# A change to a kernel

A Trainium2 kernel in raw Bass. Each change is traced through the code before it is run; then its result is given, and at the end why.

## The inputs

From the reference program:

~~~python
kernel_name = 'mk_gps_d1_gnn_r8_9b73bc'
~~~

The reference program's inputs, by name, type and shape:

~~~text
x: float32 [1250, 512]
src: int32 [21250]
dst: int32 [21250]
L0_gnn_gate_W: float32 [512, 4]
L0_gnn_gate_b: float32 [4]
L0_gnn_Wl: float32 [4, 2, 512, 512]
L0_gnn_bl: float32 [4, 2, 512]
L0_gnn_Wr: float32 [4, 2, 512, 512]
L0_mix_w_qkv: float32 [512, 1536]
L0_mix_w_out: float32 [512, 512]
L0_mix_b_out: float32 [512]
L0_ffn_gate_w: float32 [16, 512]
L0_ffn_expert_bias: float32 [16]
L0_ffn_shared_gate_up: float32 [1024, 512]
L0_ffn_shared_down: float32 [512, 512]
L0_ffn_expert_gate_up: float32 [16, 1024, 512]
L0_ffn_expert_down: float32 [16, 512, 512]
~~~

## The kernel

This version passes the check below. Parts that the changes do not touch are left out, as marked.

~~~python
import math
from contextlib import ExitStack
import concourse.bass as bass
from concourse import mybir
from concourse.alu_op_type import AluOpType as ALU
F32, F32R, BF16 = mybir.dt.float32, mybir.dt.float32r, mybir.dt.bfloat16
I16, I32, U32 = mybir.dt.int16, mybir.dt.int32, mybir.dt.uint32
ACT = mybir.ActivationFunctionType
AX = mybir.AxisListType
P = 128
N, D, E = 1250, 512, 21250
NT = math.ceil(N / P)
NP = NT * P
LAST = N - (NT - 1) * P
KD = D // P
CHUNKS = [(0, 428), (428, 426), (854, 426)]
EPS = 1e-5
ET = math.ceil(E / P)
EFULL = E // P
# ... lines 20 to 29 stand in the diff
NE, TOPK, FF = 16, 3, 512
GU = 2 * FF
# ... lines 32 to 38 left out
def program(nc, x, src, dst, gate_w, gate_b, wl, bl, wr, w_qkv, w_out, b_out, ffn_gate, ffn_bias,
# ... lines 40 to 42 left out
    def at(name, shape, dtype, offset):
        return nc.alloc_sbuf_tensor_at(name, shape, dtype, offset=base + offset)
    size = {F32: 4, F32R: 4, BF16: 2, I16: 2, I32: 4, U32: 4}
    place = [0]
    def here(name, shape, dtype):
        n = size[dtype]
        for s in shape[1:]:
            n *= s
        t = at(name, shape, dtype, place[0])
        place[0] += (n + 31) // 32 * 32
        assert base + place[0] <= nc.sbuf_usable_end, (name, place[0])
        return t
    ident = here("ident", [P, P], F32)
    ones_row = here("ones_row", [1, P], F32)
    valid = here("valid", [P, NT], F32)
    coef = here("coef", [P, NT, GE], F32)
    inv_nat = here("inv_nat", [P, NT], F32)
    stats = here("stats", [P, NT, 6], F32)
# ... lines 61 to 82 stand in the diff
    bo = here("bo", [1, D], F32)
    gw = here("gw", [P, KD, GE], F32)
    b1_rows = here("b1_rows", [GE * KD, P], F32)
    gb = here("gb", [P, GE], F32)
# ... lines 87 to 91 left out
    io8 = here("io8", [P, 8], F32)
    eq = here("eq", [P, NT, 2, GE], F32)
# ... lines 94 to 103 stand in the diff
    e_mm = here("e_mm", [P, 2, 2], F32)
    win = here("win", [NW, 2], F32)
# ... lines 106 to 127 stand in the diff
    xg = here("xg", [P, ROW], F32)
    xt = [here(f"xt{s}", [P, KD, P], F32R) for s in "HL"]
# ... lines 130 to 137 left out
    slot = here("slot", [P, 1], F32)
# ... lines 139 to 141 left out
    XR = here("XR", [P, NT, ROW], F32)
# ... lines 143 to 166 left out
    B = [ctx.enter_context(nc.psum_tensor(f"B{i}", [P, 512], F32)) for i in range(8)]
# ... lines 168 to 170 left out
    ready = {n: sem(n) for n in (
        "x_in", "edge_fill", "edge_in", "wqkv_in", "small_in", "consts", "chain", "pool_chain",
# ... lines 173 to 186 stand in the diff
    raw_in = [sem(f"raw_in{i}") for i in range(WB // RB)]
    S = ready
    block = ctx.enter_context(nc.Block())
    def cols(n):
        return slice(n * P, (n + 1) * P)
    def wait_first(eng, name, value):
        eng.wait_ge(S[name], value)
        eng.sem_inc(S["waited"], 1)
    def bank4(b):
        return B[b][:, :].rearrange("p (k n) -> p k n", k=KD)
# ... lines 197 to 208 left out
    def _(sp):
        sp.wait_ge(S["x_in"], 1)
        sp.dma_start(X[:, 0:NT - 1, :], x[0:(NT - 1) * P, :].rearrange("(t p) d -> p t d", p=P)).then_inc(S["x_in"], 16)
        sp.dma_start(X[0:LAST, NT - 1, :], x[(NT - 1) * P:N, :]).then_inc(S["x_in"], 16)
        sp.wait_ge(S["edge_fill"], 1)
        for k, t in enumerate((dst, src)):
            sp.dma_start(e_raw[:, 0, k, :], t[0:P * P].rearrange("(t p) -> t p", p=P)).then_inc(S["edge_in"], 16)
            sp.dma_start(e_raw[0:EFULL - P, 1, k, :],
                         t[P * P:EFULL * P].rearrange("(t p) -> t p", p=P)).then_inc(S["edge_in"], 16)
# ... lines 218 to 233 stand in the diff
        sp.dma_start(fg_raw[:, :], ffn_gate).then_inc(S["f_small"], 16)
        sp.dma_start(fb[:, :], ffn_bias.partition_broadcast(P)).then_inc(S["f_small"], 16)
        sp.dma_start(out[0:(NT - 1) * P, :].rearrange("(t p) d -> p t d", p=P), X[:, 0:NT - 1, :]).then_inc(S["f_filled"], 16)
        sp.dma_start(out[(NT - 1) * P:N, :], X[0:LAST, NT - 1, :]).then_inc(S["f_filled"], 16)
        sp.wait_ge(S["f_consts"], 1)
        sp.dma_start(out[DUMP:DUMP + P, :], zero_row[:, :]).then_inc(S["f_filled"], 16)
        per = 8
# ... lines 241 to 252 left out
    def _(pool):
        done = [0]
        def link(ins):
            done[0] += 1
            ins.then_inc(S["pool_chain"], 1)
            pool.wait_ge(S["pool_chain"], done[0])
        imprecise = dict(allow_small_or_imprecise_dtypes=True)
        link(pool.memset(X[96:P, NT - 1, :], 0.0))
        pool.sem_inc(S["x_in"], 1)
# ... lines 262 to 267 stand in the diff
        link(pool.memset(valid[:, :], 1.0))
        link(pool.affine_select(out=valid[:, :], in_=valid[:, :], compare_op=ALU.is_ge, fill=0.0,
                                base=N - 1, pattern=[[-P, NT]], channel_multiplier=-1))
        pool.iota(iota_key[:, :].rearrange("p (a w) -> p a w", a=NT), pattern=[[KEY, NT], [1, WIN]], base=0,
# ... lines 272 to 292 left out
        pool.wait_ge(S["bounds_out"], 1)
        for h in range(HP):
# ... lines 295 to 308 stand in the diff
        pool.sem_inc(S["f_consts"], 1)
        link(pool.memset(XR[:, :, D:ROW], 0.0))
# ... lines 311 to 317 left out
        link(pool.affine_select(out=upper[:, :], in_=upper[:, :], compare_op=ALU.is_gt, fill=0.0,
                                base=0, pattern=[[1, P]], channel_multiplier=-1))
# ... lines 320 to 337 left out
        def tile():
            g = pool.snap(tile_no, min_val=0, max_val=TILES - 1)
            pool.wait_ge(S["xt_tpe"], g + 1)
            pool.wait_ge(S["xg_read"], g + 1)
            pool.dma_start(xg[:, :], slots[bass.ds(g * P + P, P), :]).then_inc(S["xg_in"], 16)
# ... lines 343 to 353 stand in the diff
            with pool.Fori(0, n):
                tile()
        add_rows(pool.snap(tile_no, min_val=NT + NE, max_val=TILES))
    @block.scalar
    def _(act):
# ... lines 359 to 361 left out
        for i in range(NT):
            act.wait_ge(S["xt_pe"], i + 1)
            act.activation(XT[:, :, cols(i)], B[i % 2][:, :].rearrange("p (k n) -> p k n", k=KD),
# ... lines 365 to 376 stand in the diff
                act.wait_ge(S["q_done"], 11 + i)
            else:
                act.wait_ge(S["k_done"], i - 1)
            act.activation(expo[i % 2][:, :], B[2 + i % 2][:, :], ACT.Exp).then_inc(S["k_exp"], 1)
# ... lines 381 to 405 stand in the diff
        for i in range(NT):
            act.wait_ge(S["f_tpe"], i + 1)
            act.activation(xft[i % 2][:, :, :], B[i % 2][:, :].rearrange("p (k n) -> p k n", k=KD),
                           ACT.Copy).then_inc(S["f_tdone"], 1)
# ... lines 410 to 412 left out
        def prep_h(n, q, par):
            act.wait_ge(S["prep_pe"], n + 1)
            dest = GUW[0][:, par, :, cols(q)] if q < GU // P else DNW[0][:, par, :, cols(q - GU // P)]
            act.activation(dest, bank4(6 + q % 2), ACT.Copy).then_inc(S["prep_h"], 1)
        for q in range(WB):
            prep_h(q, q, 0)
        def xt_high(n):
# ... lines 420 to 431 stand in the diff
            par = None if e is None else (e + 1) & 1
            def blocks(lo):
                if first:
                    for q in range(lo, lo + 3):
                        wait_first(act, "prep_pe", e * WB + (WB + q + 1))
                        if q < GU // P:
                            dest = GUW[0][:, bass.ds(par, 1), :, cols(q)]
                        else:
                            dest = DNW[0][:, bass.ds(par, 1), :, cols(q - GU // P)]
# ... lines 441 to 454 left out
        rows(act.snap(tile_no, min_val=NT + NE, max_val=TILES))
    @block.vector
    def _(dve):
        done = [0]
        def link(ins):
            done[0] += 1
            ins.then_inc(S["chain"], 1)
            dve.wait_ge(S["chain"], done[0])
# ... lines 463 to 506 left out
        link(dve.tensor_scalar(lohi[:, 2:3], lohi[:, 1:2], -1.0, 256.0, ALU.mult, ALU.add))
        link(dve.tensor_scalar(lohi[:, 2:3], lohi[:, 2:3], float(ET - 1), None, ALU.min))
        link(dve.tensor_scalar(lohi[:, 3:4], lohi[:, 2:3], float(VISITS), None, ALU.add))
# ... lines 510 to 516 stand in the diff
        dve.wait_ge(S["mix_setup"], 1)
        link(dve.tensor_copy(b1[:, :], B[7][:, 0:GE * KD]))
        link(dve.tensor_tensor(lg[:, :, 0:GE], B[6][:, 0:NT * GE].rearrange("p (t e) -> p t e", e=GE),
# ... lines 520 to 523 left out
        dve.sem_inc(S["ex_max"], 1)
# ... lines 525 to 529 left out
        for i in range(NT):
            last = dve.max(top8[:, i, :], lg[:, i, :])
        link(last)
        for i in range(NT):
            last = dve.max_index(idx8[:, i, :], top8[:, i, :], lg[:, i, :])
# ... lines 535 to 538 left out
        link(dve.tensor_tensor(eq[:, :, 0, :], eq[:, :, 0, :], eq[:, :, 1, :], ALU.add))
        link(dve.tensor_tensor(coef[:, :, :], eq[:, :, 0, :], lg[:, :, 0:GE], ALU.mult))
        def feature(n, dest, e_tile, bank, exp_sem, done_sem):
# ... lines 542 to 552 stand in the diff
            for r in (slice(0, 64), slice(64, P)):
                dve.tensor_copy(KVB[r, h, r], b[r, r])
                last = dve.tensor_copy(KSB[r, h, r], b[r, P:P + 1].to_broadcast([64, 64]))
# ... lines 556 to 625 stand in the diff
        dve.tensor_copy(fgT[:, :, :], B[2][:, 0:KD * NE].rearrange("p (k e) -> p k e", e=NE)).then_inc(S["fgt_done"], 1)
        dve.wait_ge(S["f_small"], 32)
        dve.wait_ge(S["f_aff"], 1)
        link(dve.tensor_tensor(score[:, :, :], aff[:, :, :], fb[:, :].unsqueeze(1).to_broadcast([P, NT, NE]), ALU.add))
        for i in range(NT):
            last = dve.max(f8[:, i, :], score[:, i, :])
        link(last)
        for i in range(NT):
            last = dve.max_index(f8i[:, i, :], f8[:, i, :], score[:, i, :])
# ... lines 635 to 656 left out
        counts = B[4][:, NT * NE:(NT + 1) * NE]
# ... lines 658 to 686 left out
        dve.sem_inc(S["ht_l"], 1)
# ... lines 688 to 702 left out
            dve.sem_inc(S["meta_done"], 1)
# ... lines 704 to 708 left out
        def tile(e, first):
# ... lines 710 to 718 left out
            dve.wait_ge(S["sig_done"], g + 1)
            dve.tensor_tensor(ug[:, :], sig[:, :], B[0][:, :], ALU.mult).then_inc(S["t_chain"], 1)
            blocks(0)
            dve.wait_ge(S["t_chain"], g * STEPS + (STEPS))
# ... lines 723 to 730 stand in the diff
            blocks(6)
            dve.wait_ge(S["ht_h"], g + 1)
            low_part(ht[1][:, :, :], ht[0][:, :, :], bank4(3), "ht_l")
            blocks(9)
# ... lines 735 to 741 stand in the diff
        def product(bank, pairs, start=True, stop=True):
            todo = []
            for a, b in pairs:
                if isinstance(a, tuple):
                    todo += [(a[0], b[0]), (a[0], b[1]), (a[1], b[0])]
                else:
                    todo.append((a, b))
            for n, (a, b) in enumerate(todo):
                last = pe.matmul(bank, a, b, start=start and n == 0, stop=stop and n == len(todo) - 1)
            return last
# ... lines 752 to 754 left out
        for g, n in ((0, P), (1, ET - P)):
            pe.transpose(T[:, g, 0, 0:n], e_f[0:n, g, 3, :], ident[0:n, 0:n])
            pe.transpose(T[:, g, 1, 0:n], e_f[0:n, g, 1, :], ident[0:n, 0:n])
            for k in range(2):
                c = k * ET + g * P
                last = pe.matmul(B[3][0:NW, c:c + n], e_mm[0:n, g, k:k + 1].to_broadcast([n, NW]), ident[0:n, 0:n],
                                 start=True, stop=True)
        last.then_inc(S["edge_pe"], 1)
        for i in range(NT):
# ... lines 764 to 766 left out
            for k in range(KD):
                last = pe.transpose(B[i % 2][:, cols(k)], XN[:, i, cols(k)], ident[:, :])
            last.then_inc(S["xt_pe"], 1)
        pe.wait_ge(S["edge_bounds"], 1)
        for k in range(3):
            last = pe.matmul(B[4][0:1, k * NW:(k + 1) * NW], lohi[:, 2 + k:3 + k], ident[0:NW, 0:NW], start=True, stop=True)
        last.then_inc(S["edge_pe"], 1)
        pe.wait_ge(S["xt_done"], NT)
        pe.wait_ge(S["small_in"], 16 * (GE + 3))
        for i in range(NT):
# ... lines 777 to 789 stand in the diff
                pe.wait_ge(S["k_done"], i - 1)
            product(B[2 + i % 2][:, :], [(XT[:, k, cols(i)], WQKV[:, k, D:2 * D]) for k in range(KD)])\
                .then_inc(S["k_pe"], 1)
            if i >= 2:
# ... lines 794 to 803 stand in the diff
            product(B[6 + h % 2][:, 0:P + 1], [(K[:, i, cols(h)], V[:, i, h, 0:P + 1]) for i in range(NT)])\
                .then_inc(S["kv_pe"], 1)
        pe.wait_ge(S["kv_done"], HP)
        for n in range(12):
            (c, w), h = CHUNKS[n // HP], n % HP
            if n >= 2:
                pe.wait_ge(S["at_done"], n - 1)
# ... lines 811 to 866 stand in the diff
            for n in range(12):
                (c, w), j = CHUNKS[n // KD], n % KD
                pe.wait_ge(S["h_done"], e * 12 + n + 1)
                product(B[n % 2][:, 0:w], [(W4[0][:, k, cols(j)], GT[:, k, c:c + w]) for k in range(KD)]
                        + [(W4[1][:, k, cols(j)], XT[:, k, c:c + w]) for k in range(KD)]).then_inc(S["h_pe"], 1)
            pe.wait_ge(S["h_done"], e * 12 + 14)
            pe.wait_ge(w_in[2], e * 16 + 16)
            for i in range(NT):
                pe.wait_ge(S["g_done"], e * NT + i + 1)
                product(B[2 + i % 2][:, :], [(HT[:, k, cols(i)], W4[2][:, k, :]) for k in range(KD)])\
                    .then_inc(S["g_pe"], 1)
# ... lines 878 to 892 stand in the diff
        last.then_inc(S["fgt_pe"], 1)
        pe.wait_ge(S["f_xn"], NT)
        pe.wait_ge(S["fgt_done"], 1)
        for i in range(NT):
            if i >= 2:
                pe.wait_ge(S["f_lg"], i - 1)
            for k in range(KD):
                last = pe.transpose(B[i % 2][:, cols(k)], XR[:, i, cols(k)], ident[:, :])
            last.then_inc(S["f_tpe"], 1)
# ... lines 902 to 904 left out
        def weight_block(q):
            for k in range(KD):
                last = pe.transpose(B[6 + q % 2][:, cols(k)], raw[:, q, cols(k)], ident[:, :])
# ... lines 908 to 918 left out
        def transpose_rows(n):
            pe.wait_ge(S["xg_in"], n * 16)
            for k in range(KD):
                last = pe.transpose(B[2][:, cols(k)], xg[:, cols(k)], ident[:, :])
            last.then_inc(S["xt_tpe"], 1)
        transpose_rows(1)
        tile_no = pe.alloc_register("pe_tile")
        pe.reg_mov(tile_no, 0)
        previous = pe.alloc_register("pe_previous")
# ... lines 928 to 934 stand in the diff
                    last = pe.matmul(B[5][:, :], ht[a][:, k, :],
                                     DNW[b][:, bass.ds(par, 1), k, :].rearrange("p o n -> p (o n)"),
                                     start=k == 0 and n == 0, stop=k == KD - 1 and n == 2)
            last.then_inc(S["dn_pe"], 1)
        def tile(e, first):
# ... lines 940 to 950 left out
            for half, done in ((0, "gate_pe"), (1, "up_pe")):
                for k in range(KD):
                    for n, (a, b) in enumerate(((0, 0), (0, 1), (1, 0))):
                        last = pe.matmul(B[half][:, :], xt[a][:, k, :],
# ... lines 955 to 973 left out
        down(pe.snap(tile_no, min_val=NT + NE, max_val=TILES))
# ... lines 975 to 978 left out
def kernel(**inputs):
# ... lines 980 to 984 left out
    for name in _INS:
        a = np.ascontiguousarray(inputs[name])
        arrays[f"in_{name}"] = a
        args.append(nc.dram_tensor(f"in_{name}", a.shape, mybir.dt.from_np(a.dtype), kind="ExternalInput").ap())
    args.append(nc.dram_tensor("out_rows", (N + P, D), F32, kind="ExternalOutput").ap())
# ... lines 990 to 992 left out
~~~

## The check

Each version is built for the chip and then run in the instruction-level simulator with its race detector on. The run must end, and the outputs must be finite and agree with the reference within bounds. A version can fail by a data race, a semaphore race, a deadlock, NaN or inf, wrong values, a read of memory that it has not written, or a refusal by the build. The simulator fills memory that was never written with NaN and refuses most reads of bytes that still belong to an earlier tile.

## Change 1, to the kernel above

~~~diff
--- before.py
+++ after.py
@@ -20,10 +20,14 @@
 ETAIL = E - EFULL * P
 WIN = 32
 NW = NP // WIN
-VISITS = 7
+VISITS = 6
+LONG = 3 * NW
 ETP = ET + VISITS
 KEY = 1312
 WC = NT * WIN
+PAIR_AFTER_Q = {2 * p + 1: p for p in range(6)}
+PAIR_AFTER_KV = {i: 6 + i for i in range(NT)}
+PAIR_AFTER_O = {2 * q + 1: 16 + q for q in range(4)}
 GE = 4
 HP = 4
 VW = 130
@@ -61,22 +65,22 @@
     mv = here("mv", [P, NT, 2], F32)
     rstd = here("rstd", [P, 4, NT], F32)
     b1 = here("b1", [P, GE * KD], F32)
-    bounds_i = here("bounds_i", [1, 3 * NW], I32)
-    place[0] = 8192
+    bounds_i = here("bounds_i", [1, 3 * NW + 1], I32)
+    ones_r = here("ones_r", [P, 2], F32R)
+    assert place[0] <= 4096
+    place[0] = 4096
     X = here("X", [P, NT, D], F32)
     XN = here("XN", [P, NT, D], F32)
     XT = here("XT", [P, KD, NP], F32)
-    AT0 = place[0]
-    AT = here("AT", [P, NT, NP], F32)
+    AT = here("AT", [P, NT, NP], I16)
     R0 = place[0]
-    place[0] = AT0
+    XN_L = at("XN_L", [P, NT, D], F32R, 4096 + NT * D * 4)
     K = here("K", [P, NT, D], F32)
     V = here("V", [P, NT, HP, VW], F32)
-    assert place[0] <= R0
-    place[0] = R0
     QT = here("QT", [P, KD, NP], F32)
+    W0 = place[0]
     WQKV = here("WQKV", [P, KD, 3 * D], F32)
-    WO = here("WO", [P, KD, D], F32)
+    WO = at("WO", [P, KD, D], F32, W0)
     expo = [here(f"expo{i}", [P, 512], F32) for i in range(2)]
     KVB = here("KVB", [P, HP, P], F32)
     KSB = here("KSB", [P, HP, P], F32)
@@ -94,10 +98,11 @@
     keyT = here("keyT", [P, ETP], F32)
     lowT = here("lowT", [P, ETP], F32)
     iota_key = here("iota_key", [P, WC], I16)
-    iota_low = here("iota_low", [P, P], BF16)
+    iota_low = here("iota_low", [P, P], I16)
     neg_win = here("neg_win", [P, NW], F32)
-    EDGE0 = place[0]
-    place[0] = AT0
+    low1 = here("low1", [P, 2, VISITS, P], BF16)
+    key1 = here("key1", [P, 2, VISITS, WC], BF16)
+    place[0] = R0
     e_raw = here("e_raw", [P, 2, 2, P], I32)
     e_int = here("e_int", [P, 2, 2, P], I32)
     e_f = here("e_f", [P, 2, 4, P], F32)
@@ -106,22 +111,21 @@
     ok = here("ok", [NW, 3, ET], F32)
     it_t = here("it_t", [NW, 2, ET], F32)
     lohi = here("lohi", [NW, 5], F32)
-    place[0] = R0
-    low1 = here("low1", [P, ETP, P], BF16)
-    key1 = here("key1", [P, 2, VISITS, WC], BF16)
-    long1 = here("long1", [P, 2, WC], BF16)
-    assert place[0] <= EDGE0
+    row_f = here("row_f", [1, 3 * NW], F32)
+    row_d = here("row_d", [1, NW], F32)
     place[0] = R0
     GT = here("GT", [P, KD, NP], F32)
+    XN_H = at("XN_H", [P, NT, D], F32R, place[0])
     HT = here("HT", [P, KD, NP], F32)
+    place[0] += 512
     W4 = [here(f"W{n}", [P, KD, D], F32) for n in ("l1", "r1", "l2", "r2")]
-    inv_row = here("inv_row", [P, NP], F32)
     b2 = here("b2", [1, D], F32)
     t1 = [here(f"t1_{i}", [P, D], F32) for i in range(2)]
-    t2 = [here(f"t2_{i}", [P, D], F32) for i in range(2)]
-    ones_sq = here("ones_sq", [P, P], F32)
-    G = at("G", [P, NT, D], F32, 8192 + NT * D * 4)
-    place[0] = 8192 + NT * D * 4
+    GH = here("GH", [P, NT, D], F32R)
+    GL = at("GL", [P, NT, D], F32R, 4096 + NT * D * 4)
+    conv = [here(f"conv{i}", [P, NT, P], F32R) for i in range(2)]
+    conv_low = here("conv_low", [P, NT, P], F32R)
+    place[0] = 4096 + NT * D * 4
     GUW = [here(f"GUW{s}", [P, 2, KD, GU], F32R) for s in "HL"]
     DNW = [here(f"DNW{s}", [P, 2, KD, D], F32R) for s in "HL"]
     raw = here("raw", [P, WB, D], F32)
@@ -173,14 +177,14 @@
         "edge_keys", "edge_pe", "edge_bounds", "bounds_out", "xn_done", "var_done", "std_done",
         "xt_pe", "xt_done", "lg_pe", "ex_max", "ex_exp",
         "q_pe", "q_exp", "q_done", "k_pe", "k_exp", "k_done", "v_pe", "v_done", "kv_pe", "kv_done",
-        "at_pe", "at_done", "o_pe", "o_done", "mix_setup",
-        "hot_ready", "lhot_ready", "lhot_free", "low_ready", "win_pe", "win_done",
-        "deg_pe", "inv_done", "invt_pe", "invn_done", "ag_pe", "ag_done",
-        "h_pe", "h_done", "g_pe", "g_done", "e_pe", "e_scaled", "e_gated", "e_done", "e_chain",
+        "at_pe", "den_done", "at_done", "o_pe", "o_done", "mix_setup",
+        "hot_ready", "lhot_ready", "long_pe", "long_done", "at_ready", "win_pe", "win_done",
+        "xn_h", "xn_l", "conv_done", "conv_l", "ag_low_pe", "ag_pe", "ag_inv", "ag_scaled", "ag_tpe", "ag_done",
+        "h_pe", "h_done", "g_pe", "g_h", "g_done", "e_pe", "e_scaled", "e_gated", "e_done", "e_chain",
         "f_var", "f_std", "f_xn", "f_tpe", "f_tdone", "f_lg", "f_aff", "f_sel", "f_rank", "f_slots",
         "f_consts", "f_filled", "f_small", "f_placed", "f_shared", "f_base", "fgt_pe", "fgt_done",
         "prep_pe", "prep_h", "prep_l", "xg_in", "xt_tpe", "xt_h", "xt_l", "gate_pe", "up_pe",
-        "sig_done", "hid_done", "h_tpe", "ht_h", "ht_l", "dn_pe", "y_done", "y_added", "meta_done",
+        "sig_done", "hid_done", "h_tpe", "ht_h", "ht_l", "dn_pe", "y_done", "y_added", "y_free", "meta_done",
         "t_chain", "xg_read", "f_nt", "waited",
     )}
     w_in = [sem(f"w_in{i}") for i in range(4)]
@@ -218,16 +222,18 @@
             sp.dma_start(e_raw[EFULL - P:EFULL - P + 1, 1, k, 0:ETAIL],
                          t[EFULL * P:E].rearrange("(t p) -> t p", t=1)).then_inc(S["edge_in"], 16)
         sp.dma_start(WQKV[:, :, :], w_qkv.rearrange("(k p) n -> p k n", p=P)).then_inc(S["wqkv_in"], 16)
+        sp.wait_ge(S["k_pe"], NT)
+        sp.wait_ge(S["v_pe"], NT)
         sp.dma_start(WO[:, :, :], w_out.rearrange("(k p) n -> p k n", p=P)).then_inc(S["wqkv_in"], 16)
         mats = [wl[:, 0], wr[:, 0], wl[:, 1], wr[:, 1]]
-        sp.wait_ge(S["low_ready"], 1)
-        sp.wait_ge(S["win_done"], NW + 2)
+        sp.wait_ge(S["o_pe"], NT)
         with sp.Fori(0, GE) as e:
             for m, (freed, per) in enumerate((("h_pe", 12), ("h_pe", 12), ("g_pe", NT), ("e_pe", NT))):
-                sp.wait_ge(S[freed], e * per)
+                sp.wait_ge(S[freed], e * per + 1)
                 sp.dma_start(W4[m][:, :, :], mats[m][bass.ds(e, 1)].rearrange("o (k p) n -> p (o k) n", p=P)).then_inc(w_in[m], 16)
             sp.dma_start(b2[:, :], bl[bass.ds(e, 1), 1, :]).then_inc(w_in[3], 16)
-        sp.wait_ge(S["e_done"], GE * NT)
+        sp.wait_ge(S["e_done"], GE * NT + 2)
+        sp.wait_ge(S["conv_done"], (GE + 1) * NT + 2)
         for r in range(WB // RB):
             w = sh_gu[r * RB * P:(r + 1) * RB * P, :] if r < 2 else sh_dn
             sp.dma_start(raw[:, r * RB:(r + 1) * RB, :], w.rearrange("(q p) d -> p q d", p=P)).then_inc(raw_in[r], 16)
@@ -262,6 +268,7 @@
         pool.memset(e_raw[:, :, 0, :], N - 1)
         link(pool.memset(e_raw[:, :, 1, :], 8191))
         pool.sem_inc(S["edge_fill"], 1)
+        link(pool.memset(ones_r[:, :].bitcast(F32), 1.0))
         link(pool.memset(ident[:, :], 0.0))
         link(pool.affine_select(out=ident[:, :], in_=ident[:, :], compare_op=ALU.not_equal, fill=1.0,
                                 base=0, pattern=[[-1, P]], channel_multiplier=1))
@@ -295,14 +302,16 @@
             last = pool.tensor_copy(V[:, :, h, P:P + 1], valid[:, :].unsqueeze(2))
         link(last)
         pool.sem_inc(S["mix_setup"], 1)
-        pool.wait_ge(S["win_done"], NW + 2)
-        link(pool.memset(ones_sq[:, :], 1.0))
-        pool.sem_inc(S["low_ready"], 1)
+        for i in range(NT):
+            pool.wait_ge(S["xn_h"], i + 1)
+            pool.tensor_tensor(XN_L[:, i, :], XN[:, i, :], XN_H[:, i, :].bitcast(F32), ALU.subtract).then_inc(S["xn_l"], 1)
+        pool.sem_inc(S["e_done"], 2)
         with pool.Fori(0, GE) as e:
             for i in range(NT):
-                pool.wait_ge(S["e_gated"], e * NT + i + 1)
-                pool.tensor_tensor(X[:, i, :], X[:, i, :], t2[i % 2][:, :], ALU.add).then_inc(S["e_done"], 1)
-        pool.wait_ge(S["e_done"], GE * NT)
+                pool.wait_ge(S["e_gated"], e * NT + i + 3)
+                pool.tensor_tensor(X[:, i, :], X[:, i, :], t1[i % 2][:, :], ALU.add).then_inc(S["e_done"], 1)
+        pool.wait_ge(S["e_done"], GE * NT + 2)
+        pool.wait_ge(S["conv_done"], (GE + 1) * NT + 2)
         link(pool.memset(zero_row[:, :], 0.0))
         link(pool.memset(fill[:, :], 0.0))
         link(pool.iota(fill[:, TCOL:TCOL + 1], pattern=[[0, 1]], base=DUMP, channel_multiplier=1, **imprecise))
@@ -343,11 +352,13 @@
             add_rows(g)
             pool.reg_add(tile_no, tile_no, 1)
         def add_rows(g):
-            wait_first(pool, "y_done", g + 1)
+            wait_first(pool, "y_done", g + 2)
             pool.indirect_dma_start(
                 out=out, out_offset=bass.IndirectOffsetOnAxis(ap=y_tok[:, 0:1], axis=0),
                 in_=y[:, :], in_offset=None, compute_op=ALU.add).then_inc(S["y_added"], 16)
             pool.wait_ge(S["y_added"], g * 16 + 16)
+            pool.sem_inc(S["y_free"], 1)
+        pool.sem_inc(S["y_free"], 1)
         pool.wait_ge(S["f_nt"], 1)
         with pool.Fori(0, NE + 1) as e:
             n = pool.value_load(nt_i[0:1, bass.ds(e, 1)], min_val=1, max_val=NT)
@@ -365,12 +376,19 @@
                            ACT.Copy).then_inc(S["xt_done"], 1)
         act.wait_ge(S["ex_max"], 1)
         act.activation(lg[:, :, 0:GE], lg[:, :, 0:GE], ACT.Exp).then_inc(S["ex_exp"], 1)
+        def window_pair(p):
+            for w in (2 * p, 2 * p + 1):
+                act.wait_ge(S["win_pe"], w + 1)
+                act.activation(AT[:, :, w * WIN:(w + 1) * WIN],
+                               B[6 + w % 2][:, 0:WC].rearrange("p (a w) -> p a w", a=NT), ACT.Copy).then_inc(S["win_done"], 1)
         for n in range(12):
             c, w = CHUNKS[n // KD]
             act.wait_ge(S["q_pe"], n + 1)
             if n >= 2:
                 act.wait_ge(S["q_done"], n - 1)
             act.activation(expo[n % 2][:, 0:w], B[n % 2][:, 0:w], ACT.Exp).then_inc(S["q_exp"], 1)
+            if n in PAIR_AFTER_Q:
+                window_pair(PAIR_AFTER_Q[n])
         for i in range(NT):
             act.wait_ge(S["k_pe"], i + 1)
             if i < 2:
@@ -381,25 +399,47 @@
             act.wait_ge(S["v_pe"], i + 1)
             act.activation(V[:, i, :, 0:P], B[4 + i % 2][:, :].rearrange("p (h m) -> p h m", h=HP),
                            ACT.Copy).then_inc(S["v_done"], 1)
-        act.wait_ge(S["o_done"], NT)
-        act.sem_inc(S["win_done"], 2)
-        with act.Fori(0, NW // 2) as w2:
-            for h in range(2):
-                wait_first(act, "win_pe", w2 * 2 + h + 3)
-                act.activation(AT[:, :, bass.ds(w2 * (2 * WIN) + h * WIN, WIN)],
-                               B[h][:, 0:WC].rearrange("p (a w) -> p a w", a=NT), ACT.Copy).then_inc(S["win_done"], 1)
+            window_pair(PAIR_AFTER_KV[i])
+        act.wait_ge(S["kv_pe"], HP)
+        for n in range(12):
+            c, w = CHUNKS[n // HP]
+            act.wait_ge(S["at_pe"], n + 1)
+            if n < 2:
+                act.wait_ge(S["k_done"], NT - 1 + n)
+            else:
+                act.wait_ge(S["at_done"], n - 1)
+            act.activation(expo[n % 2][:, 0:w], B[2 + n % 2][:, 0:w], ACT.Copy, bias=1e-6).then_inc(S["den_done"], 1)
+            if n < NT:
+                act.activation(XN_H[:, n, :], XN[:, n, :], ACT.Copy).then_inc(S["xn_h"], 1)
+        for i in sorted(PAIR_AFTER_O):
+            window_pair(PAIR_AFTER_O[i])
+        act.wait_ge(S["at_ready"], 1)
+        for i in range(2):
+            act.activation(conv[i][:, :, :], AT[:, :, cols(i)], ACT.Copy).then_inc(S["conv_done"], 1)
+        for i in range(NT):
+            act.wait_ge(S["ag_inv"], i + 1)
+            if i >= 2:
+                act.wait_ge(S["ag_tpe"], i - 1)
+            act.activation(t1[i % 2][:, :], B[4 + i % 2][:, :], ACT.Copy, scale=inv_nat[:, i:i + 1]).then_inc(S["ag_scaled"], 1)
+            act.activation(conv[i % 2][:, :, :], AT[:, :, cols((i + 2) % NT)], ACT.Copy).then_inc(S["conv_done"], 1)
+        act.wait_ge(S["ag_tpe"], NT)
         act.sem_inc(S["h_done"], 2)
         act.wait_ge(S["small_in"], 16 * (GE + 3))
         with act.Fori(0, GE) as e:
             for n in range(12):
                 (c, w), j = CHUNKS[n // KD], n % KD
-                wait_first(act, "h_pe", e * 12 + n + 1)
+                wait_first(act, "h_pe", e * 12 + n + 2)
                 act.activation(HT[:, j, c:c + w], B[n % 2][:, 0:w], ACT.Relu,
                                bias=b1[:, bass.ds(e * KD + j, 1)]).then_inc(S["h_done"], 1)
             for i in range(NT):
-                act.wait_ge(S["e_pe"], e * NT + i + 1)
+                act.wait_ge(S["g_pe"], e * NT + i + 2)
+                act.activation(GH[:, i, :], B[2 + i % 2][:, :], ACT.Copy).then_inc(S["g_h"], 1)
+            for i in range(NT):
+                act.wait_ge(S["e_pe"], e * NT + i + 2)
+                act.wait_ge(S["e_done"], e * NT + i + 1)
                 act.activation(t1[i % 2][:, :], B[4 + i % 2][:, :], ACT.Copy,
                                scale=inv_nat[:, i:i + 1]).then_inc(S["e_scaled"], 1)
+                act.activation(conv[i % 2][:, :, :], AT[:, :, cols((i + 2) % NT)], ACT.Copy).then_inc(S["conv_done"], 1)
         act.wait_ge(S["f_var"], 1)
         act.activation(rstd[:, 1, :], rstd[:, 0, :], ACT.Sqrt).then_inc(S["f_std"], 1)
         act.preload_act_table(ACT.Sigmoid)
@@ -420,12 +460,13 @@
             act.wait_ge(S["xt_tpe"], n)
             act.activation(xt[0][:, :, :], bank4(2), ACT.Copy).then_inc(S["xt_h"], 1)
         xt_high(1)
+        act.sem_inc(S["y_done"], 1)
         tile_no = act.alloc_register("act_tile")
         act.reg_mov(tile_no, 0)
         def rows(g):
             act.wait_ge(S["dn_pe"], g + 1)
             act.wait_ge(S["meta_done"], g + 2)
-            act.wait_ge(S["y_added"], g * 16)
+            act.wait_ge(S["y_free"], g + 1)
             act.activation(y[:, :], B[5][:, :], ACT.Copy, scale=y_gate[:, 0:1]).then_inc(S["y_done"], 1)
         def tile(e, first):
             g = act.snap(tile_no, min_val=0, max_val=TILES - 1)
@@ -510,7 +551,10 @@
         link(dve.tensor_tensor(lohi[:, 4:5], lohi[:, 3:4], lohi[:, 0:1], ALU.max))
         dve.sem_inc(S["edge_bounds"], 1)
         dve.wait_ge(S["edge_pe"], 2)
-        link(dve.tensor_copy(bounds_i[:, :], B[4][0:1, 0:3 * NW]))
+        link(dve.tensor_copy(row_f[:, :], B[4][0:1, 0:3 * NW]))
+        link(dve.tensor_tensor(row_d[:, :], row_f[:, 2 * NW:3 * NW], row_f[:, NW:2 * NW], ALU.subtract))
+        link(dve.tensor_copy(bounds_i[:, 0:LONG], row_f[:, :]))
+        link(dve.tensor_reduce(bounds_i[:, LONG:LONG + 1], row_d[:, :], AX.X, ALU.max))
         dve.sem_inc(S["bounds_out"], 1)
         dve.wait_ge(S["small_in"], 16 * (GE + 3))
         dve.wait_ge(S["lg_pe"], NT + 1)
@@ -542,11 +586,26 @@
             dve.wait_ge(S[exp_sem], n + 1)
             link(dve.tensor_scalar(e_tile, e_tile, 1.0, None, ALU.min))
             dve.scalar_tensor_tensor(dest, bank, 0.0, e_tile, op0=ALU.max, op1=ALU.add).then_inc(S[done_sem], 1)
+        def one_hots(slot, v, tile_col, window):
+            dve.tensor_scalar(low1[:, slot, v, :], iota_low[:, :], lowT[:, tile_col], None, ALU.is_equal)
+            return dve.tensor_scalar(key1[:, slot, v, :], iota_key[:, :], keyT[:, tile_col],
+                                     neg_win[:, window], ALU.subtract, ALU.is_equal)
+        def hot_pair(p):
+            for w in (2 * p, 2 * p + 1):
+                lo = dve.value_load(bounds_i[0:1, w:w + 1], min_val=0, max_val=ET - 1)
+                if w >= 2:
+                    dve.wait_ge(S["win_pe"], w - 1)
+                for v in range(VISITS):
+                    one_hots(w % 2, v, bass.ds(lo + v, 1), slice(w, w + 1)).then_inc(S["hot_ready"], 1)
+        hot_pair(0)
         for n in range(12):
             (c, w), j = CHUNKS[n // KD], n % KD
             feature(n, QT[:, j, c:c + w], expo[n % 2][:, 0:w], B[n % 2][:, 0:w], "q_exp", "q_done")
+            if n in PAIR_AFTER_Q:
+                hot_pair(PAIR_AFTER_Q[n] + 1)
         for i in range(NT):
             feature(i, K[:, i, :], expo[i % 2][:, :], B[2 + i % 2][:, :], "k_exp", "k_done")
+            hot_pair(PAIR_AFTER_KV[i] + 1)
         for h in range(HP):
             dve.wait_ge(S["kv_pe"], h + 1)
             b = B[6 + h % 2]
@@ -556,70 +615,64 @@
             last.then_inc(S["kv_done"], 1)
         for n in range(12):
             (c, w), h = CHUNKS[n // HP], n % HP
-            dve.wait_ge(S["at_pe"], n + 1)
+            dve.wait_ge(S["den_done"], n + 1)
             r = expo[n % 2][:, 0:w]
-            link(dve.tensor_scalar(r, B[2 + n % 2][:, 0:w], 1e-6, None, ALU.add))
             link(dve.reciprocal(r, r))
             dve.tensor_tensor(QT[:, h, c:c + w], B[n % 2][:, 0:w], r, ALU.mult).then_inc(S["at_done"], 1)
         for i in range(NT):
             dve.wait_ge(S["o_pe"], i + 1)
             dve.tensor_tensor(X[:, i, :], X[:, i, :], B[4 + i % 2][:, :], ALU.add).then_inc(S["o_done"], 1)
-        dve.wait_ge(S["o_pe"], NT)
-        dve.tensor_tensor(low1[:, :, :], lowT[:, :].unsqueeze(2).to_broadcast([P, ETP, P]),
-                          iota_low[:, :].unsqueeze(1).to_broadcast([P, ETP, P]), ALU.is_equal).then_inc(S["hot_ready"], 1)
-        more = dve.alloc_register("dve_more")
-        dve.reg_mov(more, 1)
-        def one_hot(dest, tile_col, w):
-            return dve.tensor_scalar(dest, iota_key[:, :], keyT[:, tile_col], neg_win[:, bass.ds(w, 1)],
-                                     ALU.subtract, ALU.is_equal)
-        with dve.Fori(0, NW // 2) as w2:
-            for h in range(2):
-                w = w2 * 2 + h
-                lo = dve.value_load(bounds_i[0:1, bass.ds(w, 1)], min_val=0, max_val=ET - 1)
-                dve.wait_ge(S["win_pe"], w + 1)
-                for v in range(VISITS):
-                    one_hot(key1[:, h, v, :], bass.ds(lo + v, 1), w).then_inc(S["hot_ready"], 1)
+            if i in PAIR_AFTER_O and PAIR_AFTER_O[i] + 1 < NW // 2:
+                hot_pair(PAIR_AFTER_O[i] + 1)
+        dve.wait_ge(S["win_done"], NW)
+        long = dve.value_load(bounds_i[0:1, LONG:LONG + 1], min_val=0, max_val=ETP)
+        with dve.If(long > 0):
+            more = dve.alloc_register("dve_more")
+            dve.reg_mov(more, 1)
+            with dve.Fori(0, NW) as w:
                 at = dve.value_load(bounds_i[0:1, bass.ds(w + NW, 1)], min_val=VISITS, max_val=ETP - 1)
                 end = dve.value_load(bounds_i[0:1, bass.ds(w + 2 * NW, 1)], min_val=VISITS, max_val=ETP - 1)
                 with dve.If(end > at):
                     with dve.Fori(at, end) as t:
                         m = dve.snap(more, min_val=1, max_val=NW * ET)
-                        dve.wait_ge(S["lhot_free"], m)
-                        one_hot(long1[:, bass.ds(m & 1, 1), :].rearrange("p o c -> p (o c)"), bass.ds(t, 1), w)\
-                            .then_inc(S["lhot_ready"], 1)
+                        one_hots(0, 0, bass.ds(t, 1), bass.ds(w, 1)).then_inc(S["lhot_ready"], 1)
+                        dve.wait_ge(S["long_pe"], m)
+                        part = AT[:, :, bass.ds(w * WIN, WIN)]
+                        dve.tensor_tensor(part, part, B[6][:, 0:WC].rearrange("p (a w) -> p a w", a=NT), ALU.add)\
+                            .then_inc(S["long_done"], 1)
+                        dve.wait_ge(S["long_done"], m)
                         dve.reg_add(more, more, 1)
-        for n, (c, w) in enumerate(CHUNKS):
-            dve.wait_ge(S["deg_pe"], n + 1)
-            link(dve.tensor_scalar(inv_row[:, c:c + w], B[n][:, 0:w], 1.0, None, ALU.max))
-            link(dve.reciprocal(inv_row[:, c:c + w], inv_row[:, c:c + w]))
-        dve.sem_inc(S["inv_done"], 1)
-        for b in range(3):
-            n = min(4, NT - 4 * b)
-            dve.wait_ge(S["invt_pe"], b + 1)
-            dve.tensor_copy(inv_nat[:, 4 * b:4 * b + n],
-                            B[3 + b][:, 0:n * P].rearrange("p (t n) -> p t n", n=P)[:, :, 0]).then_inc(S["invn_done"], 1)
-        for n in range(12):
-            (c, w), j = CHUNKS[n // KD], n % KD
-            dve.wait_ge(S["ag_pe"], n + 1)
-            dve.tensor_tensor(GT[:, j, c:c + w], B[6 + n % 2][:, 0:w], inv_row[:, c:c + w], ALU.mult)\
-                .then_inc(S["ag_done"], 1)
-        dve.wait_ge(S["invn_done"], 3)
+        dve.sem_inc(S["at_ready"], 1)
+        def low_counts(n, i):
+            with dve.If(long > 0):
+                dve.wait_ge(S["conv_done"], n + 1)
+                dve.wait_ge(S["ag_low_pe"], n + 1)
+                dve.tensor_tensor(conv_low[:, :, :], AT[:, :, cols(i)], conv[i % 2][:, :, :].bitcast(F32), ALU.subtract)\
+                    .then_inc(S["conv_l"], 1)
+        for i in range(NT):
+            low_counts(i, i)
+            dve.wait_ge(S["ag_pe"], i + 1)
+            link(dve.tensor_scalar(inv_nat[:, i:i + 1], B[2 + i % 2][:, 0:1], 1.0, None, ALU.max))
+            dve.reciprocal(inv_nat[:, i:i + 1], inv_nat[:, i:i + 1]).then_inc(S["ag_inv"], 1)
+            if i >= 1:
+                dve.wait_ge(S["ag_tpe"], i)
+                dve.tensor_copy(GT[:, :, cols(i - 1)], bank4((i - 1) % 2)).then_inc(S["ag_done"], 1)
+        dve.wait_ge(S["ag_tpe"], NT)
+        dve.tensor_copy(GT[:, :, cols(NT - 1)], bank4((NT - 1) % 2)).then_inc(S["ag_done"], 1)
         dve.sem_inc(S["g_done"], 2)
+        dve.sem_inc(S["e_gated"], 2)
         with dve.Fori(0, GE) as e:
             for i in range(NT):
-                dve.wait_ge(S["g_pe"], e * NT + i + 1)
-                dve.tensor_copy(G[:, i, :], B[2 + i % 2][:, :]).then_inc(S["g_done"], 1)
+                dve.wait_ge(S["g_h"], e * NT + i + 1)
+                dve.tensor_tensor(GL[:, i, :], B[2 + i % 2][:, :], GH[:, i, :].bitcast(F32), ALU.subtract).then_inc(S["g_done"], 1)
             for i in range(NT):
+                low_counts(e * NT + (i + NT), i)
                 dve.wait_ge(S["e_scaled"], e * NT + i + 1)
-                if i >= 2:
-                    dve.wait_ge(S["e_done"], e * NT + i - 1)
-                else:
-                    dve.wait_ge(S["e_done"], e * NT)
-                dve.tensor_tensor(t2[i % 2][:, :], t1[i % 2][:, :], B[6 + i % 2][:, :], ALU.add).then_inc(S["e_chain"], 1)
+                dve.tensor_tensor(t1[i % 2][:, :], t1[i % 2][:, :], B[6 + i % 2][:, :], ALU.add).then_inc(S["e_chain"], 1)
                 dve.wait_ge(S["e_chain"], e * NT + i + 1)
-                dve.tensor_scalar(t2[i % 2][:, :], t2[i % 2][:, :], 0.0,
+                dve.tensor_scalar(t1[i % 2][:, :], t1[i % 2][:, :], 0.0,
                                   coef[:, i, bass.ds(e, 1)], ALU.max, ALU.mult).then_inc(S["e_gated"], 1)
-        dve.wait_ge(S["e_done"], GE * NT)
+        dve.wait_ge(S["e_done"], GE * NT + 2)
         dve.wait_ge(S["f_consts"], 2)
         normalise(XR, "f_var", "f_std", "f_xn")
         dve.wait_ge(S["fgt_pe"], 1)
@@ -723,8 +776,8 @@
             dve.wait_ge(S["up_pe"], g + 1)
             dve.tensor_tensor(hid[:, :], ug[:, :], B[1][:, :], ALU.mult).then_inc(S["hid_done"], 1)
             blocks(3)
-            dve.wait_ge(S["y_added"], g * 16)
-            dve.wait_ge(S["y_done"], g)
+            dve.wait_ge(S["y_free"], g + 1)
+            dve.wait_ge(S["y_done"], g + 1)
             gates(g + 2, g * STEPS + STEPS)
             dve.wait_ge(S["xt_h"], g + 2)
             low_part(xt[1][:, :, :], xt[0][:, :, :], bank4(2), "xt_l")
@@ -735,7 +788,7 @@
             dve.reg_add(tile_no, tile_no, 1)
         experts(dve, tile)
         g = dve.snap(tile_no, min_val=NT + NE, max_val=TILES)
-        dve.wait_ge(S["y_added"], g * 16)
+        dve.wait_ge(S["y_free"], g + 1)
         gates(g + 1, g * STEPS + STEPS - 1)
     @block.tensor
     def _(pe):
@@ -777,13 +830,26 @@
             product(B[6][:, i * GE:(i + 1) * GE], [(XT[:, k, cols(i)], gw[:, k, :]) for k in range(KD)])\
                 .then_inc(S["lg_pe"], 1)
         pe.transpose(B[7][:, 0:GE * KD], b1_rows[:, :], ident[0:GE * KD, 0:GE * KD]).then_inc(S["lg_pe"], 1)
-        pe.wait_ge(S["wqkv_in"], 32)
+        def window_pair(p):
+            for w in (2 * p, 2 * p + 1):
+                lo_h, b = w % 2, B[6 + w % 2][:, 0:WC]
+                if w >= 2:
+                    pe.wait_ge(S["win_done"], w - 1)
+                for v in range(VISITS):
+                    pe.wait_ge(S["hot_ready"], w * VISITS + v + 1)
+                    last = pe.matmul(b, low1[:, lo_h, v, :], key1[:, lo_h, v, :], start=v == 0, stop=v == VISITS - 1)
+                last.then_inc(S["win_pe"], 1)
+        pe.wait_ge(S["wqkv_in"], 16)
         for n in range(12):
             (c, w), j = CHUNKS[n // KD], n % KD
             if n >= 2:
                 pe.wait_ge(S["q_done"], n - 1)
             product(B[n % 2][:, 0:w], [(WQKV[:, k, cols(j)], XT[:, k, c:c + w]) for k in range(KD)])\
                 .then_inc(S["q_pe"], 1)
+            if n == 0:
+                pe.wait_ge(S["ex_max"], 1)
+            if n in PAIR_AFTER_Q:
+                window_pair(PAIR_AFTER_Q[n])
         pe.wait_ge(S["bounds_out"], 1)
         for i in range(NT):
             if i >= 2:
@@ -794,10 +860,11 @@
                 pe.wait_ge(S["v_done"], i - 1)
             product(B[4 + i % 2][:, :], [(XT[:, k, cols(i)], WQKV[:, k, 2 * D:3 * D]) for k in range(KD)])\
                 .then_inc(S["v_pe"], 1)
+            window_pair(PAIR_AFTER_KV[i])
         pe.wait_ge(S["k_done"], NT)
         pe.wait_ge(S["v_done"], NT)
         pe.wait_ge(S["mix_setup"], 1)
-        pe.wait_ge(S["ex_max"], 1)
+        pe.wait_ge(S["win_done"], 2 * (PAIR_AFTER_KV[NT - 1] + 1))
         for h in range(HP):
             if h >= 2:
                 pe.wait_ge(S["kv_done"], h - 1)
@@ -811,56 +878,75 @@
             product(B[n % 2][:, 0:w], [(KVB[:, h, :], QT[:, h, c:c + w])])
             product(B[2 + n % 2][:, 0:w], [(KSB[:, h, :], QT[:, h, c:c + w])]).then_inc(S["at_pe"], 1)
         pe.wait_ge(S["at_done"], 12)
+        pe.wait_ge(S["wqkv_in"], 32)
         for i in range(NT):
             if i >= 2:
                 pe.wait_ge(S["o_done"], i - 1)
             product(B[4 + i % 2][:, :], [(QT[:, h, cols(i)], WO[:, h, :]) for h in range(HP)]
                     + [(ones_row[:, :], bo[:, :])]).then_inc(S["o_pe"], 1)
-        pe.wait_ge(S["hot_ready"], 1)
-        pe.sem_inc(S["win_pe"], 2)
-        pe.sem_inc(S["lhot_free"], 2)
-        more = pe.alloc_register("pe_more")
-        pe.reg_mov(more, 1)
-        with pe.Fori(0, NW // 2) as w2:
-            for h in range(2):
-                w = w2 * 2 + h
-                lo = pe.value_load(bounds_i[0:1, bass.ds(w, 1)], min_val=0, max_val=ET - 1)
-                pe.wait_ge(S["win_done"], w + 1)
-                for v in range(VISITS - 1):
-                    pe.wait_ge(S["hot_ready"], w * VISITS + v + 2)
-                    pe.matmul(B[h][:, 0:WC], low1[:, bass.ds(lo + v, 1), :].rearrange("p o c -> p (o c)"),
-                              key1[:, h, v, :], start=v == 0, stop=False, skip_group_check=True)
+            if i in PAIR_AFTER_O:
+                window_pair(PAIR_AFTER_O[i])
+        long = pe.value_load(bounds_i[0:1, LONG:LONG + 1], min_val=0, max_val=ETP)
+        with pe.If(long > 0):
+            more = pe.alloc_register("pe_more")
+            pe.reg_mov(more, 1)
+            with pe.Fori(0, NW) as w:
                 at = pe.value_load(bounds_i[0:1, bass.ds(w + NW, 1)], min_val=VISITS, max_val=ETP - 1)
                 end = pe.value_load(bounds_i[0:1, bass.ds(w + 2 * NW, 1)], min_val=VISITS, max_val=ETP - 1)
                 with pe.If(end > at):
-                    with pe.Fori(at, end) as t:
-                        m = pe.snap(more, min_val=1, max_val=NW * ET)
-                        pe.wait_ge(S["lhot_ready"], m)
-                        pe.matmul(B[h][:, 0:WC], low1[:, bass.ds(t, 1), :].rearrange("p o c -> p (o c)"),
-                                  long1[:, bass.ds(m & 1, 1), :].rearrange("p o c -> p (o c)"),
-                                  start=False, stop=False, skip_group_check=True).then_inc(S["lhot_free"], 1)
+                    with pe.Fori(at, end):
+                        pe.wait_ge(S["lhot_ready"], pe.snap(more, min_val=1, max_val=NW * ET))
+                        pe.matmul(B[6][:, 0:WC], low1[:, 0, 0, :], key1[:, 0, 0, :], start=True, stop=True)\
+                            .then_inc(S["long_pe"], 1)
                         pe.reg_add(more, more, 1)
-                v = VISITS - 1
-                pe.wait_ge(S["hot_ready"], w * VISITS + v + 2)
-                pe.matmul(B[h][:, 0:WC], low1[:, bass.ds(lo + v, 1), :].rearrange("p o c -> p (o c)"),
-                          key1[:, h, v, :], start=False, stop=True, skip_group_check=True).then_inc(S["win_pe"], 1)
-        pe.wait_ge(S["win_done"], NW + 2)
-        pe.wait_ge(S["low_ready"], 1)
-        for n, (c, w) in enumerate(CHUNKS):
-            product(B[n][:, 0:w], [(ones_sq[:, :], AT[:, a, c:c + w]) for a in range(NT)]).then_inc(S["deg_pe"], 1)
-        pe.wait_ge(S["inv_done"], 1)
-        for b in range(3):
-            for i in range(4 * b, min(4 * b + 4, NT)):
-                last = pe.transpose(B[3 + b][:, cols(i - 4 * b)], inv_row[:, cols(i)], ident[:, :])
-            last.then_inc(S["invt_pe"], 1)
-        for n in range(12):
-            (c, w), j = CHUNKS[n // KD], n % KD
-            if n >= 2:
-                pe.wait_ge(S["ag_done"], n - 1)
-            product(B[6 + n % 2][:, 0:w], [(XN[:, a, cols(j)], AT[:, a, c:c + w]) for a in range(NT)])\
-                .then_inc(S["ag_pe"], 1)
-        pe.wait_ge(S["ag_done"], 12)
-        pe.wait_ge(S["invn_done"], 3)
+        def aggregate(n, i, bank, high, low, ones=None):
+            def products(counts, parts, a, stop):
+                for part in parts:
+                    last = pe.matmul(bank, counts[:, a, :], part[:, a, :], start=False if started else True,
+                                     stop=stop and part is parts[-1], skip_group_check=True)
+                    started.append(1)
+                return last
+            started = []
+            pe.wait_ge(S["conv_done"], n + 1)
+            for a in range(NT - 1):
+                products(conv[i % 2], (high, low), a, False)
+            with pe.If(long > 0):
+                pe.wait_ge(S["conv_l"], n + 1)
+                for a in range(NT):
+                    last = products(conv_low, (high,), a, False)
+                if ones is None:
+                    last.then_inc(S["ag_low_pe"], 1)
+            if ones is not None:
+                for a in range(NT):
+                    pe.matmul(ones, conv[i % 2][:, a, :], ones_r[:, :], start=a == 0, stop=False, skip_group_check=True)
+                with pe.If(long > 0):
+                    for a in range(NT):
+                        last = pe.matmul(ones, conv_low[:, a, :], ones_r[:, :], start=False, stop=False,
+                                         skip_group_check=True)
+                    last.then_inc(S["ag_low_pe"], 1)
+            return products(conv[i % 2], (high, low), NT - 1, True)
+        def transpose_rows_out(i):
+            pe.wait_ge(S["ag_scaled"], i + 1)
+            if i >= 2:
+                pe.wait_ge(S["ag_done"], i - 1)
+            for k in range(KD):
+                last = pe.transpose(B[i % 2][:, cols(k)], t1[i % 2][:, cols(k)], ident[:, :])
+            last.then_inc(S["ag_tpe"], 1)
+        pe.wait_ge(S["xn_l"], NT)
+        pe.sem_inc(S["ag_low_pe"], 1)
+        for i in range(NT):
+            if i < 2:
+                pe.wait_ge(S["o_done"], NT - 1 + i)
+            else:
+                pe.wait_ge(S["ag_scaled"], i - 1)
+            aggregate(i, i, B[4 + i % 2][:, :], XN_H, XN_L, ones=B[2 + i % 2][:, 0:2]).then_inc(S["ag_pe"], 1)
+            if i >= 1:
+                transpose_rows_out(i - 1)
+        transpose_rows_out(NT - 1)
+        pe.wait_ge(S["ag_done"], NT)
+        pe.sem_inc(S["h_pe"], 1)
+        pe.sem_inc(S["g_pe"], 1)
+        pe.sem_inc(S["e_pe"], 1)
         with pe.Fori(0, GE) as e:
             for m in range(2):
                 pe.wait_ge(w_in[m], e * 16 + 16)
@@ -878,15 +964,11 @@
             pe.wait_ge(S["g_done"], e * NT + NT + 2)
             pe.wait_ge(w_in[3], e * 32 + 32)
             for i in range(NT):
-                if i >= 2:
-                    pe.wait_ge(S["e_gated"], e * NT + i - 1)
-                else:
-                    pe.wait_ge(S["e_gated"], e * NT)
+                pe.wait_ge(S["e_gated"], e * NT + i + 1)
                 product(B[6 + i % 2][:, :], [(HT[:, k, cols(i)], W4[3][:, k, :]) for k in range(KD)]
                         + [(ones_row[:, :], b2[:, :])])
-                product(B[4 + i % 2][:, :], [(AT[:, a, cols(i)], G[:, a, :]) for a in range(NT)])\
-                    .then_inc(S["e_pe"], 1)
-        pe.wait_ge(S["e_gated"], GE * NT)
+                aggregate(e * NT + (i + NT), i, B[4 + i % 2][:, :], GH, GL).then_inc(S["e_pe"], 1)
+        pe.wait_ge(S["e_gated"], GE * NT + 2)
         pe.wait_ge(S["f_small"], 32)
         for k in range(KD):
             last = pe.transpose(B[2][:, k * NE:(k + 1) * NE], fg_raw[:, cols(k)], ident[0:NE, 0:NE])
@@ -928,7 +1010,7 @@
         pe.reg_mov(previous, 1)
         def down(g):
             pe.wait_ge(S["ht_l"], g + 1)
-            pe.wait_ge(S["y_done"], g)
+            pe.wait_ge(S["y_done"], g + 1)
             par = pe.snap(previous, min_val=0, max_val=1)
             for k in range(KD):
                 for n, (a, b) in enumerate(((0, 0), (0, 1), (1, 0))):
~~~

### Trace

1. Hunks in order.
 - Constants: VISITS 7→6, `LONG`, three `PAIR_AFTER_*` maps.
 - Layout: `bounds_i` gains a word, `ones_r` is new, AT becomes I16, XN_L lies on XN, WO lies on WQKV, and the edge scratch moves to R0.
 - `low1` becomes two slots, as `key1` already is. XN_H, GH, GL, `conv`, `conv_low` replace G, t2, `inv_row`.
 - SP: the WO load waits for K and V. W4 waits move by one, and raw waits also on `conv_done`.
 - Pool: XN_L, additions from t1, `y_free`.
 - ACT: windows into AT, denominators, XN_H, conv, scaling, GH.
 - DVE: `long`, `hot_pair`, `low_counts`, GT copies, GL, gating in t1.
 - PE: windows in B6/B7, `aggregate`, transposes to B0/B1.
 - Experts: `y_done` and `y_free` offsets.

2. Bytes. The printed small tiles sum to 512+512+64+160+64+256+96+160+64+512+32 = 2432, under the 4096 assert. X, XN and XT take 20480 each and AT 10·1280·2 = 25600, so R0 = 91136. From R0: K ends 20480, V 41280, QT 61760 (= W0), WQKV 86336, expo 90432, KVB 92480, KSB 94528. In the later layout GT ends 20480, HT/XN_H 40960, then +512 gives 41472; W4 ends 74240, b2 76288, t1 80384, GH 100864, conv 111104, conv_low 116224. The last is 207360 absolute. Against 208 KiB = 212992, 5632 bytes remain before `base`, whose value is in a left-out line. The expert tiles start lower than before. No overflow is shown.

3. Does XN_H overwrite live V? It covers V's first 20480 bytes. ACT executes `act.wait_ge(S["kv_pe"], HP)` first, and every V read is a kv matmul. Closed. XN_L shares XN's bytes; `pool.wait_ge(S["xn_h"], i + 1)` follows ACT's read of that row, and the PE transposes of XN preceded XT. The subtraction is in place at equal addresses.

4. Does WO overwrite live WQKV? SP waits `k_pe` NT and `v_pe` NT; Q products precede them, and the Trainium skill's TensorE page says matmuls complete in program order. `wqkv_in` ≥16 can only mean the first DMA, since the second is issued afterwards. W4 lies over QT and WO; SP waits `o_pe` NT. Closed.

5. Edge scratch over K: about 12.3 KB, below V. PE's reads end at `edge_pe` 2, for which DVE waits; row_f and row_d are chained by `link`, and the K writes come later on DVE. Closed.

6. Windows, w=0,1: DVE fills slots 0 and 1, `hot_ready` 1..12; PE waits w·6+v+1. For w=2, DVE waits `win_pe` 1 (slot 0 read) and PE waits `win_done` 1 (B6 copied). The increment sits on the key1 write while low1 is written earlier; the vector queue is strict FIFO, so low1 is covered. For w=39 `hot_ready` reaches 240. The largest column is 166+5 = 171, below ETP = 173.

7. B6/B7 are shared with logits and b1: PE waits `ex_max` after product 0, and DVE read both banks before raising it. Before kv, PE waits `win_done` 32 (16 pairs); pair 16 follows `kv_done` HP. Closed.

8. Deadlock in the interleave? PE pair p follows Q product 2p+1; hot_pair(p+1) follows the DVE feature 2p+1, and ACT's pair p follows exp 2p+1. Pair 1 on PE needs hot_ready 18, whose DVE step needs q_exp 2, issued before ACT's pair 0. At KV, hot_pair(7+i) waits for PE pair 6+i. At O, hot_pair(17) after o 1 waits win_pe 33, 34 from PE's pair 16. Every wait points backwards. Closed.

9. Denominator: expo[0] was last read by K feature 8, hence `k_done` ≥9 for n=0 and 10 for n=1; later trips wait `at_done` n−1. PE reuses B2/B3 after `at_done`, which follows `den_done`. Closed.

10. conv against low1/key1, whose bytes it may cover: ACT waits `at_ready`. Its `dve.sem_inc` could run ahead of the datapath, but DVE first waited `win_done` NW, so every one-hot had been consumed; the long path waits `long_done`. Each long trip reuses B6 and slot 0 only after that wait. Closed.

11. conv rotation: two initial fills, then ACT refills conv[i%2] after `ag_inv` i+1, hence after `ag_pe` i+1. In the expert loop n=10 needs `conv_done` 11 = 2+9, met by the fill at i=8 with column (8+2)%10 = 0. Last total 2+10+40 = 52 = (GE+1)·NT+2, the value SP and Pool await. Closed.

12. `aggregate`: the first matmul has `start=True`, later ones False, also inside the If. The ones group sits in its own bank B2/B3, so no `first_mm` clears the other's bits. It never sets stop; the PSUM page says `last_mm` has no effect and that a synchronised read of an open group is allowed. `ag_pe` is on a later matmul. `ones_r` is written by the pool memset, before the pool work that leads to `mix_setup`.

13. Bank reuse: aggregate 0 and 1 wait `o_done` 9 and 10 for B4 and B5; i≥2 waits `ag_scaled` i−1. Transpose i≥2 waits `ag_done` i−1, delivered by DVE trip i−1. With long>0, `ag_low_pe` starts at 1 and DVE waits n+1, so conv_low is rewritten only after use. Closed.

14. Experts: `e_gated` starts at 2; PE waits e·10+i+1, meaning item i−2 gated, freeing B4+i%2 and B6+i%2. t1: ACT waits `e_done` e·10+i+1, with 2 initial, so Pool has added item i−2. Pool waits e_gated +3. g and h use the same offset. GH and GL of expert e+1 follow its `g_pe`, after expert e's aggregates on PE. HT over XN_H: ACT waited `ag_tpe` NT. SP's h_pe ≥1 comes from `pe.sem_inc` before PE waits on w_in. Closed.

15. Values: six visits hold at most 768 edges per cell, exact in I16. Denser windows take the long path, since `long` is max(end − (lo+6)). High plus low F32R parts replace the fp32 features; counts are split when long>0.

16. y: y_done and y_free start at 1; tile g raises y_done to g+2, awaited by Pool; ACT waits y_free g+1, meaning g additions ended after `y_added`. The last DVE wait matches. Closed.

17. Nothing fails in the printed lines. The remaining risk is the builder: forty unrolled `value_load`s on DVE and F32R operands filled through a bitcast; the Trainium skill does not say. The riskiest new access is XN_H written over V, closed by ACT's wait on `kv_pe` HP. The forecast is a pass.

Verdict before the run: it passes the check (chance of passing: 75 in 100).

### Result

The version passed the check.

## Why change 1 passed

A near version failed with a data race:

~~~text
PsumBankConflict: PSUM bank conflict (core 0): PE WRITE(B3) and the earlier DVE READ(B3) both use PSUM bank 3, partitions 0-31, and nothing orders them: the earlier instruction is DVE instruction #668 and engine PE is only synchronized with DVE instructions through #667.
Prior Instruction I-4490 : DVE TensorScalarPtr wait:S[ag_pe]>=1 out=[dt.float32@inv_nat_53_set:[[10, 128], [1, 1]]] in=[dt.float32@B3_set:[[512, 128], [1, 1]], 1] op0=AluOpType.max reverse0=False op1=AluOpType.bypass reverse1=False apply_transpose=False is_tensor_scalar_addr=False is_scalar_tensor_tensor=False is_tensor_tensor_scan=False negate_second_output=False  update:S[chain]++1
[cut]
~~~

From that version to this one:

~~~diff
--- before.py
+++ after.py
@@ -653,5 +653,5 @@
             low_counts(i, i)
             dve.wait_ge(S["ag_pe"], i + 1)
-            link(dve.tensor_scalar(inv_nat[:, i:i + 1], B[3][:, 2 * i:2 * i + 1], 1.0, None, ALU.max))
+            link(dve.tensor_scalar(inv_nat[:, i:i + 1], B[2 + i % 2][:, 0:1], 1.0, None, ALU.max))
             dve.reciprocal(inv_nat[:, i:i + 1], inv_nat[:, i:i + 1]).then_inc(S["ag_inv"], 1)
             if i >= 1:
@@ -940,5 +940,5 @@
             else:
                 pe.wait_ge(S["ag_scaled"], i - 1)
-            aggregate(i, i, B[4 + i % 2][:, :], XN_H, XN_L, ones=B[3][:, 2 * i:2 * i + 2]).then_inc(S["ag_pe"], 1)
+            aggregate(i, i, B[4 + i % 2][:, :], XN_H, XN_L, ones=B[2 + i % 2][:, 0:2]).then_inc(S["ag_pe"], 1)
             if i >= 1:
                 transpose_rows_out(i - 1)
~~~

The easiest place to break is the degree count. PE forms it with `ones_r` and DVE reads it while PE already runs the next aggregate.

In the near version every count sat in `B[3][:, 2 * i:2 * i + 2]`. DVE's `max` for the first row, `wait:S[ag_pe]>=1`, reads B3. PE goes on to aggregate 1, whose waits on `o_done` at 10 and `conv_done` at 2 do not follow that read; the `conv_l` wait, which would, runs only when `long` is above 0. Its ones matmuls write other columns of B3 with nothing ordering them after that read. The message names DVE #668 and a PE write of B3; that the write belongs to aggregate 1 is likely, since the PE instruction is not printed.

Disjoint columns do not help. The Trainium skill's PSUM page says two engines on one bank and quadrant collide whichever bytes they touch, and the message reports the bank.

Here `ones=B[2 + i % 2][:, 0:2]` puts neighbouring rows in different banks. Row i returns to its bank only after `pe.wait_ge(S["ag_scaled"], i - 1)`. ACT raises that after `act.wait_ge(S["ag_inv"], i + 1)`, and DVE raises `ag_inv` on the reciprocal after the linked read. So row 2 follows the read of row 0. For rows 0 and 1, PE had waited `at_done` 12, after the last denominator reads of B2 and B3.

The trace in hindsight. The forecast was right, but the real risk was only half closed. Step 13 quotes the deciding wait, "i≥2 waits `ag_scaled` i−1", yet applies it to B4 and B5. Step 12 places the ones group in "its own bank B2/B3" and checks `first_mm`, the missing stop and the place of `ag_pe`. No step asks whether DVE's read of the count is over before PE rewrites that bank.

Step 8 is false: "Pair 1 on PE needs hot_ready 18". Pair 1 is windows 2 and 3, so it needs up to 24; 18 serves window 2. The conclusion stands.

Step 6 guessed that strict FIFO covers the completion of `low1`; the skill states queue order. Step 2 rested on the left-out `base`. The pass settles space, the `value_load`s and F32R operands for the build and simulator; a chip was not run.

To carry over. When a pipelined matmul leaves small results that another engine reads while PE already runs the next matmuls, check the PSUM bank and quadrant rather than the columns: the next matmul into that bank and quadrant needs a wait that follows the read, or a different bank or quadrant.
